# A change to a kernel

A Trainium2 kernel in raw Bass. Each change is traced through the code before it is run; then its result is given, and at the end why.

## The inputs

From the reference program:

~~~python
kernel_name = 'mk_xattn_seq_d4_seqx_r4_3f62eb'
~~~

The reference program's inputs, by name, type and shape:

~~~text
x: float32 [8, 512, 256]
ctx_768: float32 [8, 64, 192]
L0_xattn_Wq1: float32 [256, 1024]
L0_xattn_Wk1: float32 [256, 1024]
L0_xattn_Wv1: float32 [256, 1024]
L0_xattn_Wo1: float32 [1024, 256]
L0_xattn_bo1: float32 [256]
L0_xattn_Wq2: float32 [256, 1024]
L0_xattn_Wk2: float32 [192, 1024]
L0_xattn_Wv2: float32 [192, 1024]
L0_xattn_Wo2: float32 [1024, 256]
L0_xattn_bo2: float32 [256]
L0_xattn_Wp: float32 [256, 2048]
L0_xattn_bp: float32 [2048]
L0_xattn_W2: float32 [1024, 256]
L0_xattn_b2: float32 [256]
L0_xattn_g1: float32 [256]
L0_xattn_be1: float32 [256]
L0_xattn_g2: float32 [256]
L0_xattn_be2: float32 [256]
L0_xattn_g3: float32 [256]
L0_xattn_be3: float32 [256]
L1_xattn_pre_w1: float32 [192, 256]
L1_xattn_pre_w2: float32 [256, 256]
L1_xattn_norm_w: float32 [4, 256]
L1_xattn_in_proj_w: float32 [4, 1024, 256]
L1_xattn_conv_w: float32 [4, 512, 4]
L1_xattn_conv_b: float32 [4, 512]
L1_xattn_x_proj_w: float32 [4, 48, 512]
L1_xattn_dt_proj_w: float32 [4, 512, 16]
L1_xattn_dt_proj_b: float32 [4, 512]
L1_xattn_A_log: float32 [4, 512, 16]
L1_xattn_D_param: float32 [4, 512]
L1_xattn_out_proj_w: float32 [4, 256, 512]
L1_xattn_final_norm_w: float32 [256]
L2_xattn_ln1_w: float32 [256]
L2_xattn_ln1_b: float32 [256]
L2_xattn_ln2_w: float32 [192]
L2_xattn_ln2_b: float32 [192]
L2_xattn_ln3_w: float32 [256]
L2_xattn_ln3_b: float32 [256]
L2_xattn_Wq: float32 [256, 256]
L2_xattn_Wkv: float32 [192, 512]
L2_xattn_Wproj: float32 [256, 256]
L2_xattn_bproj: float32 [256]
L2_xattn_W1: float32 [256, 1024]
L2_xattn_b1: float32 [1024]
L2_xattn_W2: float32 [1024, 256]
L2_xattn_b2: float32 [256]
L3_xattn_Wq: float32 [256, 256]
L3_xattn_bq: float32 [256]
L3_xattn_Wk: float32 [256, 192]
L3_xattn_bk: float32 [256]
L3_xattn_Wv: float32 [256, 192]
L3_xattn_bv: float32 [256]
L3_xattn_Wd: float32 [256, 256]
L3_xattn_bd: float32 [256]
L3_xattn_g_q: float32 [256]
L3_xattn_be_q: float32 [256]
L3_xattn_g_kv: float32 [192]
L3_xattn_be_kv: float32 [192]
~~~

## The kernel

This version passes the check below. Parts that the changes do not touch are left out, as marked.

~~~python
from contextlib import ExitStack
import concourse.bass as bass
from concourse import mybir
F32 = mybir.dt.float32
ALU = mybir.AluOpType
ACT = mybir.ActivationFunctionType
AX = mybir.AxisListType
P = 128
B, T, D, DC = 8, 512, 256, 192
PRE, S1 = 64, 576
KD = D // P
M = 64
# ... lines 13 to 15 left out
LAYERS, DI, DS, DTR, TAPS = 4, 512, 16, 16, 4
KI = DI // P
# ... lines 18 to 31 left out
class Count:
    def __init__(self, n=0):
        self.before, self.n = 0, n
    def __call__(self, ahead=0):
        return self.before + (self.n + ahead)
    def add(self, k=1):
        self.n += k
    def round(self, i, share, start=0):
        self.before, self.n = i * share + start, 0
class Core:
    def __init__(self, nc, ctx, dram):
        self.nc, self.ctx, self.dram = nc, ctx, dram
# ... lines 44 to 47 left out
        self.ident = sb("ident", [P, P])
        self.mean_d = sb("mean_d", [P, P])
        self.mean_c = sb("mean_c", [P, P])
        self.weights = [sb("weights0", [P, 8192]), sb("weights1", [P, 8192])]
        self.work = sb("work", [P, 25728])
        self.banks = ctx.enter_context(nc.psum_tensor("banks", [P, 8, 512], F32))
        self.lane_v, self.lane_s = self.banks[:, 6, :], self.banks[:, 7, :]
# ... lines 55 to 57 left out
        self.loaded = self.sem("loaded")
        self.w_loaded = [self.sem("w0_loaded"), self.sem("w1_loaded")]
        self.context_lanes, self.context_norm = Lanes(self, "context"), Norm(self, "context")
        self.w_count = [0, 0]
    def sem(self, name):
        return self.ctx.enter_context(self.nc.semaphore(name))
    def v(self, name, j=0, n=1):
        at = VEC[name][0] + j
# ... lines 66 to 77 left out
class Lanes:
    def __init__(self, core, stage):
        self.v_full, self.v_free = core.sem(f"{stage}_v_full"), core.sem(f"{stage}_v_free")
        self.s_full, self.s_free = core.sem(f"{stage}_s_full"), core.sem(f"{stage}_s_free")
class Norm:
    def __init__(self, core, stage):
        self.squared = core.sem(f"{stage}_squared")
# ... lines 85 to 87 left out
def load_weights(e, core, side, parts):
    for at, src in parts:
        rows, cols = src.shape
# ... lines 91 to 103 left out
        mm = e.matmul(core.lane_v[:, 0:N], mean[0:r, :], ap, start=(k == 0), stop=(k == len(x) - 1))
# ... lines 105 to 109 left out
    for k, (r, _) in enumerate(x):
        mm = e.matmul(core.lane_s[:, 0:N], mean[0:r, :], squared[0:r, k, :], start=(k == 0), stop=(k == len(x) - 1))
# ... lines 112 to 135 left out
    e.activation(std, lane, ACT.Exp, scale=-0.5).then_inc(ln.s_free, 1)
# ... lines 137 to 148 left out
    norm_scale_dve(e, core, nm, ln, S(), [r for r, _ in x], centred, std, out, g)
# ... lines 150 to 166 left out
def self_attention(core):
    at = 0
    normed, at = core.area(at, KD, T)
    centred, at = core.area(at, KD, T)
    squared, at = core.area(at, KD, T)
    std, at = core.area(at, T)
    q, at = core.area(at, 8, T)
    k_, at = core.area(at, 8, T)
    v_, at = core.area(at, 4, INNER)
    probs, at = core.area(at, 4, 2, T)
    probsT, at = core.area(at, 2, 4, T)
    nmax, at = core.area(at, 4, 2)
    sums, at = core.area(at, 4, 2)
    rsum, at = core.area(at, 4, 2)
    wq, wk, wv, wo = (wview(core, 0, 2048 * j, 2 if j < 3 else 8, INNER if j < 3 else D) for j in range(4))
    ln, nm = Lanes(core, "self"), Norm(core, "self")
    s_full = core.sem("self_scores")
# ... lines 184 to 190 left out
    rows = [P] * KD
# ... lines 192 to 195 left out
    with core.nc.Block() as block:
        @block.sync
        def _(e):
            d = core.dram
            load_weights(e, core, 1, [(0, d["L0_xattn_Wq2"]), (2048, d["L0_xattn_Wk2"]), (4096, d["L0_xattn_Wv2"]),
                                      (6144, d["L0_xattn_Wo2"])])
# ... lines 202 to 336 left out
        def _(e):
# ... lines 338 to 342 left out
            def body(b, more):
# ... lines 344 to 353 left out
                for h in range(H0 + LAG):
# ... lines 355 to 371 left out
                    if g >= 0 and g % 4 == 3:
                        e.wait_ge(ln.s_full, S(1))
                        e.activation(q[:, g // 2, :], core.lane_s, ACT.Copy).then_inc(ln.s_free, 1)
# ... lines 375 to 377 left out
                    if more and g == VARIANCE_HEAD + 1:
                        e.wait_ge(ln.s_full, S(1))
                        e.activation(core.lane_s, core.lane_s, ACT.Ln, bias=core.eps[:]).then_inc(nm.rstd, 1)
                        e.wait_ge(nm.rstd, 2 * b + 2)
                        e.activation(core.lane_s, core.lane_s, ACT.Exp, scale=-0.5).then_inc(nm.rstd, 1)
                        S.add()
                    if more and g == VARIANCE_HEAD + 4:
                        e.wait_ge(ln.s_free, s_done(b))
# ... lines 386 to 390 left out
        def _(e):
            with e.Fori(0, B) as b:
                for n in range(H0 * UNITS):
                    slot = n % (2 * UNITS)
                    e.wait_ge(rsum_ready, b * (H0 * UNITS) + (n + 1))
                    e.tensor_tensor(probs[:, slot], probs[:, slot], rsum[:, slot, :].unsqueeze(2).to_broadcast([P, 2, T]), ALU.mult) \
# ... lines 397 to 407 stand in the diff
            norm_pe(e, core, nm, ln, *counts(), nth, x, core.mean_c, squared, N)
        @block.vector
        def _(e):
            norm_dve(e, core, nm, ln, *counts(), nth, x, out, std, out, g, N)
        @block.scalar
        def _(e):
            e.preload_act_table_set("natural_log_exp_and_others")
            norm_act(e, core, nm, ln, *counts(), nth, CROWS, out, squared, std, out, be, N)
def cross_attention(core, name, side, weights, heads, width, norm, bias, ctx_norm, prefetch):
# ... lines 417 to 420 left out
    at = 0
    normed, at = core.area(at, KD, T)
    centred, at = core.area(at, KD, T)
    squared, at = core.area(at, KD, T)
    std, at = core.area(at, T)
    q, at = core.area(at, tiles, T)
    mixed, at = core.area(at, tiles, T)
    probs, at = core.area(at, QT, heads * M)
    probsT, at = core.area(at, chunks, T)
    kblk, at = core.area(at, tiles, hpt * M)
    vblk, at = core.area(at, chunks, P)
    kmask, at = core.area(at, hpt, M)
    vmask, at = core.area(at, per_tile, P)
    ctx2, at = core.area(at, 2, 2, M)
    rowmax, at = core.area(at, QT, heads)
# ... lines 436 to 442 stand in the diff
    ln, nm = Lanes(core, name), Norm(core, name)
    masks_ready, vmask_ready = core.sem(f"{name}_kmask"), core.sem(f"{name}_vmask")
    ctx_ready = core.sem(f"{name}_ctx_ready")
    s_full = core.sem(f"{name}_scores")
    max_done, shifted = core.sem(f"{name}_max"), core.sem(f"{name}_shifted")
    exp_done = core.sem(f"{name}_exp")
    sum_done, rsum_ready = core.sem(f"{name}_sum"), core.sem(f"{name}_rsum")
    p_ready = core.sem(f"{name}_probs")
    t_full = core.sem(f"{name}_t_full")
    tv_free, ts_free = core.sem(f"{name}_tv_free"), core.sem(f"{name}_ts_free")
# ... lines 453 to 460 left out
    rows = [P] * KD
# ... lines 462 to 466 left out
    with core.nc.Block() as block:
        @block.sync
        def _(e):
            prefetch(e)
        @block.gpsimd
        def _(e):
            e.memset(kmask, 1.0).then_inc(masks_ready, 1)
            e.wait_ge(masks_ready, 1)
            e.affine_select(out=kmask, in_=kmask, compare_op=ALU.is_ge, fill=0.0, base=0,
                            pattern=[[-width, hpt], [0, M]], channel_multiplier=1).then_inc(masks_ready, 1)
            e.wait_ge(masks_ready, 2)
            e.affine_select(out=kmask, in_=kmask, compare_op=ALU.is_ge, fill=0.0, base=width - 1,
                            pattern=[[width, hpt], [0, M]], channel_multiplier=-1).then_inc(masks_ready, 1)
            def bring_context(b):
                for j in range(2):
                    for k, r in enumerate(CROWS):
                        own = context[0:r, k, bass.ts(b, M)]
                        last = e.tensor_tensor(ctx2[0:r, k, j, :], own, core.one[0:r, 0:1].to_broadcast([r, M]), ALU.mult)
                last.then_inc(ctx_ready, 1)
            bring_context(0)
            def body(b, earlier, more):
                if more:
                    e.wait_ge(ln.v_free, v_start(b))
                    bring_context(b + 1)
                for t in range(QT):
                    view = probs[:, t, :].rearrange("p (h m) -> p h m", h=heads)
                    e.wait_ge(rsum_ready, b * QT + (t + 1))
                    e.tensor_tensor(view, view, rowsum[:, t, :].unsqueeze(2).to_broadcast([P, heads, M]), ALU.mult) \
                        .then_inc(p_ready, 1)
            batches_apart(e, body)
# ... lines 497 to 655 left out
        def _(e):
            V, S = Count(), Count()
            e.preload_act_table_set("natural_log_exp_and_others")
            norm_act(e, core, nm, ln, V, S, 0, rows, centred, squared, std, normed, norm[1], T)
            def body(b, earlier, more):
                S.round(b, S_SHARE, 1)
                for m in range(1, tiles, 2):
                    e.wait_ge(ln.s_full, S(1))
                    e.activation(q[:, m, :], core.lane_s, ACT.Copy, scale=width ** -0.5).then_inc(ln.s_free, 1)
                    S.add()
                for i in range(QT):
                    e.wait_ge(shifted, b * QT + (i + 1))
                    e.activation(probs[:, i, :], probs[:, i, :], ACT.Exp).then_inc(exp_done, 1)
                    if more and i == 1:
                        norm_square_act(e, nm, ln, v_done(b), rows, centred, squared)
                for t in range(QT):
                    e.wait_ge(t_full, b * QT + (t + 1))
                    e.activation(probsT[:, 4:8, t * P:(t + 1) * P],
                                 banks[:, T_BANK[t] + 1, :].rearrange("p (c q) -> p c q", c=4), ACT.Copy).then_inc(ts_free, 1)
                    if more and t == 0:
                        norm_root_act(e, core, nm, ln, S, b + 1, std, T)
                for m in range(1, tiles, 2):
                    e.wait_ge(ln.s_full, S(1))
                    e.activation(mixed[:, m, :], out_bank(m), ACT.Copy).then_inc(ln.s_free, 1)
                    S.add()
                if more:
                    norm_bias_act(e, core, nm, b + 1, rows, normed, norm[1])
            batches_apart(e, body)
def cross_attention_0(core):
    d = core.dram
# ... lines 686 to 692 stand in the diff
    squared, at = core.area(at, KD, T)
    std, at = core.area(at, T)
    hidden, at = core.area(at, 8, T)
    gate, at = core.area(at, 2, T)
    ln, nm = Lanes(core, name), Norm(core, name)
    gelu_done = core.sem(f"{name}_gelu")
    V_SHARE, S_SHARE = (1 + 8 + 2, 1 + 8) if gated else (1 + 4 + 2, 1 + 4)
# ... lines 700 to 704 left out
    nth = lambda i: sum(which == groups[i][0] for which, _ in groups[:i])
    bank = lambda i: core.banks[:, 2 * groups[i][0] + nth(i) % 2, :]
    MEAN_AT, VARIANCE_AT = len(groups) // 4, len(groups) // 2
    before = lambda lane, i: sum(which == lane for which, _ in groups[:i])
    v_done = lambda b: b * V_SHARE + (1 + before(0, MEAN_AT) + 1)
    s_done = lambda b: b * S_SHARE + (1 + before(1, VARIANCE_AT) + 1)
    rows = [P] * KD
    with core.nc.Block() as block:
# ... lines 713 to 718 stand in the diff
            e.wait_ge(core.w_loaded[side], core.w_count[side])
            norm_pe(e, core, nm, ln, V, S, 0, x_in(0), core.mean_d, squared, T)
            def body(b, more):
# ... lines 722 to 738 left out
                e.wait_ge(ln.s_free, S())
# ... lines 740 to 781 left out
        def _(e):
# ... lines 783 to 785 left out
            def body(b, more):
                V.round(b, V_SHARE, 1)
                S.round(b, S_SHARE, 1)
                for i, (which, m) in enumerate(groups):
# ... lines 790 to 796 left out
                    if which == 1:
                        e.wait_ge(ln.s_full, S(1))
# ... lines 799 to 804 left out
                        e.activation(to, bank(i), ACT.Gelu, bias=core.v(b1, m)).then_inc(ln.s_free, 1)
                        S.add()
                    else:
                        V.add()
                        if not gated:
                            e.wait_ge(ln.v_free, V())
                            e.activation(hidden[:, m, :], hidden[:, m, :], ACT.Gelu).then_inc(gelu_done, 1)
                if more:
                    norm_bias_act(e, core, nm, b + 1, rows, normed, norm[1])
            batches(e, body)
# ... lines 815 to 821 stand in the diff
def feed_forward_2(core):
    feed_forward(core, "ff2", 0, wview(core, 0, 2048, 2, HID), wview(core, 0, 4096, 8, D), ("l3w", "l3b"), "b1", "b2_2", False,
                 lambda e: None)
def load_second(e, core):
    d = core.dram
    kv = d["L2_xattn_Wkv"]
    load_weights(e, core, 0, [(0, d["L2_xattn_Wq"]), (512, kv[:, 0:D]), (1024, kv[:, D:2 * D]), (1536, d["L2_xattn_Wproj"]),
# ... lines 829 to 832 left out
def last_attention(core):
    at = 0
    normed, at = core.area(at, KD, T)
    centred, at = core.area(at, KD, T)
    squared, at = core.area(at, KD, T)
    std, at = core.area(at, T)
    context, at = core.area(at, 2, B * M)
    q, at = core.area(at, KD, T)
    kT, at = core.area(at, KD, M)
    v_, at = core.area(at, D)
    ctx1, at = core.area(at, 2, M)
    probs, at = core.area(at, 4, M)
    probsT, at = core.area(at, T)
    mixed, at = core.area(at, KD, T)
# ... lines 847 to 853 stand in the diff
    s_full = core.sem(f"{name}_scores")
    max_done, shifted = core.sem(f"{name}_max"), core.sem(f"{name}_shifted")
    exp_done = core.sem(f"{name}_exp")
    sum_done, rsum_ready, p_ready = core.sem(f"{name}_sum"), core.sem(f"{name}_rsum"), core.sem(f"{name}_probs")
    t_full, t_free = core.sem(f"{name}_t_full"), core.sem(f"{name}_t_free")
# ... lines 859 to 861 left out
    rows = [P] * KD
# ... lines 863 to 865 left out
    with core.nc.Block() as block:
        @block.gpsimd
        def _(e):
            def bring_context(b):
                for k, r in enumerate(CROWS):
                    own = context[0:r, k, bass.ts(b, M)]
                    last = e.tensor_tensor(ctx1[0:r, k, :], own, core.one[0:r, 0:1].to_broadcast([r, M]), ALU.mult)
                last.then_inc(ctx_ready, 1)
            bring_context(0)
            with e.Fori(0, B - 1) as b:
                e.wait_ge(ln.v_free, b * V_SHARE + V_BEFORE)
                bring_context(b + 1)
# ... lines 878 to 987 left out
        def _(e):
            V, S = Count(), Count()
            e.preload_act_table_set("natural_log_exp_and_others")
            norm_act(e, core, nm, ln, V, S, 0, rows, centred, squared, std, normed, "beq", T)
            def body(b, more):
                S.round(b, S_SHARE, S_BEFORE)
                e.wait_ge(ln.s_full, S(1))
                e.activation(q[:, 1, :], core.lane_s, ACT.Identity, bias=core.v("bq", 1)).then_inc(ln.s_free, 1)
                S.add()
                e.wait_ge(shifted, b + 1)
                e.activation(probs, probs, ACT.Exp).then_inc(exp_done, 1)
                if more:
                    norm_square_act(e, nm, ln, v_done(b), rows, centred, squared)
                    norm_root_act(e, core, nm, ln, S, b + 1, std, T)
                e.wait_ge(ln.s_full, S(1))
                e.activation(mixed[:, 1, :], core.lane_s, ACT.Identity, bias=core.v("bv", 1)).then_inc(ln.s_free, 1)
                S.add()
                if more:
                    norm_bias_act(e, core, nm, b + 1, rows, normed, "beq")
            batches(e, body)
TC = 512
CHUNKS = B * S1 // TC
# ... lines 1010 to 1020 left out
STEP_GROUPS = PAIRS_N + KI
FAR = 1e25
# ... lines 1023 to 1029 stand in the diff
    return layer_of(a, layer).rearrange("(k p) n -> p k n", p=P)
def part(core, at, k, n):
    return core.weights[1][:, at:at + k * n].rearrange("p (k n) -> p k n", k=k)
def conv_part(core, j):
    return part(core, CONV_AT + j * KD * DI, KD, DI)
def layer_vec(core, first, last):
# ... lines 1036 to 1047 stand in the diff
def load_middle(e, core, layer):
    e.dma_start(part(core, XW_AT, KI, 48), tiled(core.dram["x_w"], layer)).then_inc(core.middle_loaded, 16)
    e.dma_start(core.weights[1][0:DTR, DTW_AT:DTW_AT + DI], layer_of(core.dram["dt_w"], layer)).then_inc(core.middle_loaded, 16)
# ... lines 1051 to 1068 stand in the diff
            load_weights(e, core, 0, [(6144, core.dram["L1_xattn_pre_w1"]), (6656, core.dram["L1_xattn_pre_w2"])])
        @block.tensor
        def _(e):
            e.wait_ge(core.w_loaded[0], core.w_count[0])
            for m in range(KD):
                e.wait_ge(ln.s_free, m)
                for k, r in enumerate(CROWS):
                    mm = e.matmul(core.lane_s, w1[0:r, k, m * P:(m + 1) * P], core.C[0:r, k, :], start=(k == 0), stop=(k == 1))
                mm.then_inc(ln.s_full, 1)
            e.wait_ge(ln.s_free, KD)
            for m in range(KD):
                e.wait_ge(ln.v_free, m)
                for k in range(KD):
                    mm = e.matmul(core.lane_v, w2[:, k, m * P:(m + 1) * P], hidden[:, k, :], start=(k == 0), stop=(k == KD - 1))
                mm.then_inc(ln.v_full, 1)
        @block.scalar
        def _(e):
            for m in range(KD):
                e.wait_ge(ln.s_full, m + 1)
                e.activation(hidden[:, m, :], core.lane_s, ACT.Silu).then_inc(ln.s_free, 1)
        @block.vector
        def _(e):
            for m in range(KD):
                e.wait_ge(ln.v_full, m + 1)
                e.tensor_copy(core.X[:, m, :, 0:PRE], core.lane_v.rearrange("p (b t) -> p b t", b=B)).then_inc(ln.v_free, 1)
def val(N, per, off):
    l, j = N
    return l * (BODIES * per) + (j * per + off)
def table(*names):
    return {name: i for i, name in enumerate(names)}
# ... lines 1099 to 1111 left out
def mamba(core):
    at = 0
    ring, at = core.area(at, RING, 2, TC)
    dt_rep, at = core.area(at, 2, 2, TC)
    u_rep, at = core.area(at, 2, 2, TC)
    x, at = core.area(at, 2, KI, TC)
    z, at = core.area(at, 2, KI, TC)
    dt, at = core.area(at, KI, TC)
    u, at = core.area(at, KI, TC)
    normed, at = core.area(at, 2, KD, TC + TAPS - 1)
    xdbl, at = core.area(at, TC)
    state, at = core.area(at, UN)
    decay, at = core.area(at, UN)
    decay_next, at = core.area(at, UN)
    fold, at = core.area(at, 64)
    zero, at = core.area(at, 1)
    log_1, at = core.area(at, 1)
    far, at = core.area(at, 2)
    tiny, at = core.area(at, 1)
    scrap, at = core.area(at, 24)
    bc = core.weights[0][:, 0:SP_ * 2 * TC].rearrange("p (a c t) -> p a c t", a=SP_, c=2)
    w = core.weights[1]
    z_w, x_w, out_w = part(core, ZW_AT, KD, DI), part(core, XW_AT, KI, 48), part(core, OUT_AT, KI, D)
    dt_w = w[0:DTR, DTW_AT:DTW_AT + DI]
    conv_w = [conv_part(core, j) for j in range(TAPS)]
# ... lines 1137 to 1139 left out
    ybank = [banks[:, 4, :], banks[:, 5, :]]
    lane_v, lane_s = core.lane_v, core.lane_s
    lanes = (lane_v, lane_s)
    X = core.X.rearrange("p k b t -> p k (b t)")
    chunk = lambda c: X[:, :, (c % CHUNKS) * TC:(c % CHUNKS + 1) * TC]
    scratch = core.nc.dram_tensor("mamba_bc", (2, 2, DS, TC), F32, kind="Internal").ap()
    ln = Lanes(core, "mamba")
# ... lines 1147 to 1153 stand in the diff
    u_done, kept, saved, magnitude, soft = S("u_done"), S("kept"), S("saved"), S("magnitude"), S("soft")
    rep_in = [S("rep_in0"), S("rep_in1")]
    da_full, fed, scanned, prod_d, prod_q, summed = S("da_full"), S("fed"), S("scanned"), S("prod_d"), S("prod_q"), S("summed")
    gated = S("gated")
    y_full, y_free, y_added = S("y_full"), S("y_free"), S("y_added")
# ... lines 1159 to 1198 left out
    def project_dt(e, N, pair):
        for t in (2 * pair + pair, 2 * pair + 1 - pair):
            if t in (0, 3):
                e.wait_ge(ln.s_free, s_before(N, f"H{t}"))
                e.matmul(lane_s, dt_w[:, t * P:(t + 1) * P], xdbl[0:DTR, :], start=True, stop=True).then_inc(ln.s_full, 1)
# ... lines 1204 to 1216 left out
    def late_pe(e, N, j, c, xi, nb, gone):
# ... lines 1218 to 1220 left out
            if j == E_AT[3][half]:
                project_x(e, 3, half, c + 1, lane_v, nb, ln.v_full)
# ... lines 1223 to 1235 stand in the diff
            e.wait_ge(silu, val(N, 2, 4))
        if j in G_AT:
            for k in (0, 1) if j == G_AT[0] else (2, 3):
                mm = e.matmul(lane_s[0:48, :], x_w[:, k, :], xi[:, k, :], start=(k == 0), stop=(k == KI - 1))
            if j == G_AT[1]:
                mm.then_inc(ln.s_full, 1)
# ... lines 1242 to 1244 left out
        if j == PE_F[2]:
            if N[1] >= 0:
                e.wait_ge(gated, gated_at(N, 0))
            project_z(e, N, 2, ybank[0], nb).then_inc(y_full, 1)
        if j == PE_F[1]:
            if N[1] >= 0:
                e.wait_ge(gated, gated_at(N, 1))
            else:
                e.wait_ge(y_added, 1)
            project_z(e, N, 1, ybank[1], nb).then_inc(y_full, 1)
# ... lines 1255 to 1257 left out
        if j == PE_F[3]:
            if N[1] >= 0:
                e.wait_ge(gated, gated_at(N, 2))
# ... lines 1261 to 1306 left out
        at = slice(2 * pair, 2 * pair + 2)
# ... lines 1308 to 1380 left out
    def early_act(e, N, i, c, xe, nb, nb_before):
# ... lines 1382 to 1391 left out
        if i == E_OUT[0]:
            e.wait_ge(ln.s_full, s_at(N, "E0"))
            e.activation(xe[:, 0, :], lane_s, ACT.Identity, bias=lv("conv_b", 0)).then_inc(ln.s_free, 1)
# ... lines 1395 to 1399 left out
            last = e.scalar_tensor_tensor(out=nb[:, k, TAPS - 1:], in0=chunk(c + 2)[:, k, :], scalar=lv("norm", k), in1=lane_v,
                                          op0=ALU.mult, op1=ALU.mult)
            if k == 1:
                last.then_inc(ln.v_free, 1)
    def gate(e, N, k, zi):
# ... lines 1405 to 1407 left out
        e.tensor_tensor(zi[:, k, :], ybank[k % 2], zi[:, k, :], ALU.mult).then_inc(gated, 1)
# ... lines 1409 to 1416 left out
    def soft_finish(e, N, t):
        e.wait_ge(soft, soft_at(N, t, 2))
        e.scalar_tensor_tensor(out=dt[:, t, :], in0=dt[:, t, :], scalar=0.0, in1=banks[:, soft_slot(t) + 1, :],
# ... lines 1420 to 1432 stand in the diff
        if h == 1:
            last.then_inc(prod_d, 1)
    def next_decay_act(e):
        e.activation(decay_next, layer_vec(core, "A_log", "A_log"), ACT.Exp).then_inc(decay_exp, 1)
    def bound_decay(e):
        e.tensor_tensor(decay_next, decay_next, tiny.to_broadcast([P, UN]), ALU.add).then_inc(decay_ready, 1)
    def times_x(e, N, pair, xi, c):
        e.wait_ge(soft, soft_at(N, 2 * pair + 1, 3))
        at = slice(2 * pair, 2 * pair + 2)
        e.tensor_tensor(u[:, at, :], dt[:, at, :], xi[:, at, :], ALU.mult).then_inc(u_done, 1)
# ... lines 1443 to 1460 stand in the diff
    def spread_dt(e, k):
        s = k % 2
# ... lines 1463 to 1470 left out
    def store_bc(e, N, b):
        e.wait_ge(ln.s_free, s_at(N, "G"))
        e.dma_start(scratch[b].rearrange("c s t -> (c s) t"), xdbl[DTR:DTR + 2 * DS, :]).then_inc(bc_stored, 16)
    def load_bc(e, N, a, q, b):
        e.dma_start(bc[64 * q:64 * q + 64, a, :, :], scratch[b][:, 2 * a + q, :].partition_broadcast(64)).then_inc(bc_ready[a // 2], 16)
    with core.nc.Block() as block:
        @block.sync
        def _(e):
            store_bc(e, (0, -1), 0)
            e.wait_ge(bc_stored, 16)
            e.wait_ge(u_done, KI)
# ... lines 1482 to 1526 left out
            e.wait_ge(core.first_loaded, FIRST_LOAD * (LAYERS + 1))
            e.wait_ge(core.z_loaded, Z_LOAD * (LAYERS + 1))
            e.wait_ge(core.middle_loaded, MIDDLE_LOAD * (LAYERS + 1))
            e.wait_ge(core.out_loaded, OUT_LOAD * (LAYERS + 1))
        @block.tensor
# ... lines 1532 to 1538 stand in the diff
            e.wait_ge(core.middle_loaded, MIDDLE_LOAD)
            e.wait_ge(core.out_loaded, OUT_LOAD)
            for j in range(PAIRS_N):
                late_pe(e, (0, -1), j, -1, x[:, 0], normed[:, 0], z[:, 0])
                early_pe(e, (0, -1), j, -1, normed[:, 1])
            e.matmul(ybank[1], core.ident[:], z[:, 1, 0, :], start=True, stop=True).then_inc(summed, 1)
            with e.Fori(0, LAYERS // 2) as l:
                for n in range(BODIES):
                    N, c = (l, n), n % CHUNKS
                    layer = l * 2 + n // CHUNKS
                    for j in range(PAIRS_N):
                        k, a = j // SP_, j % SP_
                        if a == 0:
                            if c == 0 and j == 0:
# ... lines 1553 to 1559 stand in the diff
                            e.wait_ge(core.z_loaded, layer * Z_LOAD + 2 * Z_LOAD)
                        if c == 1 and j == min(PE_B):
                            e.wait_ge(core.out_loaded, layer * OUT_LOAD + 2 * OUT_LOAD)
# ... lines 1563 to 1572 left out
            e.wait_ge(gated, gated_at(previous(N), KI - 1))
            for m in range(KD):
                for k in range(KI):
                    mm = e.matmul(lanes[1 - m], out_w[:, k, m * P:(m + 1) * P], z[:, (BODIES - 1) % 2, k, :], start=(k == 0), stop=(k == KI - 1))
                mm.then_inc((ln.s_full, ln.v_full)[m], 1)
        @block.vector
        def _(e):
# ... lines 1580 to 1585 stand in the diff
            e.memset(scrap[:, 1:2], 0.0).then_inc(prod_d, 1)
            e.memset(scrap[:, 2:3], 0.0).then_inc(prod_d, 1)
            e.memset(scrap[:, 3:4], 0.0).then_inc(gated, 1)
            for i in range(RING - 1):
                e.memset(scrap[:, 4 + i:5 + i], 0.0).then_inc(summed, 1)
            e.wait_ge(core.first_loaded, FIRST_LOAD)
# ... lines 1592 to 1642 left out
            for m in range(KD):
                e.wait_ge((ln.s_full, ln.v_full)[m], (s_at(previous(N), "E2"), v_at(previous(N), "E1"))[m] + 1)
                xc = chunk(CHUNKS - 1)[:, m, :]
                e.tensor_tensor(xc, xc, lanes[1 - m], ALU.add)
        @block.scalar
        def _(e):
# ... lines 1649 to 1659 left out
            with e.Fori(0, LAYERS // 2) as l:
                for n in range(BODIES):
# ... lines 1662 to 1668 left out
                    for i in range(UN):
# ... lines 1670 to 1677 left out
                        if c == CHUNKS - 1 and i == H_OUT[0]:
                            e.wait_ge(core.middle_loaded, layer * MIDDLE_LOAD + 2 * MIDDLE_LOAD)
                        if c == CHUNKS - 2 and i == E_OUT[0]:
                            e.wait_ge(core.first_loaded, layer * FIRST_LOAD + 2 * FIRST_LOAD)
                        late_act(e, N, n, i, c, x[:, (n + 1) % 2], z[:, (n + 1) % 2], z[:, n % 2])
                        early_act(e, N, i, c, x[:, n % 2], normed[:, n % 2], normed[:, (n + 1) % 2])
                        if c == CHUNKS - 1 and i == 41:
                            next_decay_act(e)
        @block.gpsimd
# ... lines 1687 to 1695 stand in the diff
            bound_decay(e)
            for pair in range(2):
                times_x(e, (0, -1), pair, x[:, 0], 0)
            with e.Fori(0, LAYERS // 2) as l:
                for n in range(BODIES):
                    N, c = (l, n), n % CHUNKS
                    layer = l * 2 + n // CHUNKS
                    for j in range(PAIRS_N):
                        k, a = j // SP_, j % SP_
                        if k == 0:
                            e.wait_ge(bc_ready[a // 2], val(N, 64, 64))
                        if a == 0:
                            e.wait_ge(rep_in[k % 2], rep_at(N, k))
                        e.wait_ge(summed, val(N, PAIRS_N, j + 1))
                        e.tensor_tensor(ring_pair(n, j), u_rep[:, k % 2], bc[:, a, 0, :].unsqueeze(1).to_broadcast([P, 2, TC]), ALU.mult) \
                            .then_inc(fed, 1)
                        q = j - BEHIND
                        if q >= 0 and by_pool(q):
# ... lines 1714 to 1724 stand in the diff
                    if c == CHUNKS - 1:
                        e.wait_ge(core.middle_loaded, layer * MIDDLE_LOAD + 2 * MIDDLE_LOAD)
                        build_diag(e)
                        e.wait_ge(decay_exp, layer + 2)
                        bound_decay(e)
SET_UP = 6
def final_norm(core):
    squared, _ = core.area(0, 2, KD, T)
    full, logged, rooted = core.sem("final_full"), core.sem("final_logged"), core.sem("final_rooted")
    squared_ready, scaled = core.sem("final_squared"), core.sem("final_scaled")
# ... lines 1735 to 1738 left out
        def _(e):
            load_second(e, core)
        @block.tensor
        def _(e):
            for b in range(B):
                e.wait_ge(squared_ready, b + 1)
                if b >= 2:
                    e.wait_ge(scaled, b - 1)
                for k in range(KD):
                    mm = e.matmul(lane(b), core.mean_d[:], squared[:, b % 2, k, :], start=(k == 0), stop=(k == KD - 1))
                mm.then_inc(full, 1)
        @block.scalar
        def _(e):
            e.preload_act_table_set("natural_log_exp_and_others")
            for b in range(2):
                e.activation(squared[:, b], x_in(b), ACT.Square).then_inc(squared_ready, 1)
            for b in range(B):
                e.wait_ge(full, b + 1)
                e.activation(lane(b), lane(b), ACT.Ln, bias=core.eps[:]).then_inc(logged, 1)
                if b + 2 < B:
                    e.activation(squared[:, b % 2], x_in(b + 2), ACT.Square).then_inc(squared_ready, 1)
                e.wait_ge(logged, b + 1)
                e.activation(lane(b), lane(b), ACT.Exp, scale=-0.5).then_inc(rooted, 1)
        @block.vector
        def _(e):
            for b in range(B):
                e.wait_ge(rooted, b + 1)
                for k in range(KD):
                    x = core.X[:, k, b, PRE:S1]
                    last = e.scalar_tensor_tensor(out=x, in0=x, scalar=core.v("final", k), in1=lane(b), op0=ALU.mult, op1=ALU.mult)
                last.then_inc(scaled, 1)
CONSTS = 6
LOADS = 16 * 5
def start(core):
    d = core.dram
    c_ready = core.const_ready
    with core.nc.Block() as block:
        @block.sync
        def _(e):
            e.dma_start(core.vec[:], d["vec"]).then_inc(core.loaded, 16)
            for k in range(KD):
                e.dma_start(core.X[:, k, :, PRE:S1], d["xT"][k * P:(k + 1) * P]).then_inc(core.loaded, 16)
            load_weights(e, core, 0, [(0, d["L0_xattn_Wq1"]), (2048, d["L0_xattn_Wk1"]), (4096, d["L0_xattn_Wv1"]),
                                      (6144, d["L0_xattn_Wo1"])])
            e.dma_start(core.C[:, 0, :], d["ctxT"][0:P]).then_inc(core.loaded, 16)
            e.dma_start(core.C[0:DC - P, 1, :], d["ctxT"][P:DC]).then_inc(core.loaded, 16)
        @block.gpsimd
        def _(e):
            e.memset(core.mean_d[:], 1.0 / D).then_inc(c_ready, 1)
            e.memset(core.mean_c[:], 1.0 / DC).then_inc(c_ready, 1)
            e.memset(core.eps[:], EPS).then_inc(c_ready, 1)
            e.memset(core.ident[:], 0.0).then_inc(c_ready, 1)
            e.memset(core.one[:], 1.0).then_inc(c_ready, 1)
            e.wait_ge(c_ready, 5)
# ... lines 1793 to 1805 stand in the diff
    with ExitStack() as ctx:
        core = Core(nc, ctx, dram)
# ... lines 1808 to 1849 left out
def kernel(**inputs):
# ... lines 1851 to 1854 left out
    dram = {n: nc.dram_tensor(f"in_{n}", a.shape, F32, kind="ExternalInput").ap() for n, a in arrays.items()}
# ... lines 1856 to 1859 left out
~~~

## The check

Each version is built for the chip and then run in the instruction-level simulator with its race detector on. The run must end, and the outputs must be finite and agree with the reference within bounds. A version can fail by a data race, a semaphore race, a deadlock, NaN or inf, wrong values, a read of memory that it has not written, or a refusal by the build. The simulator fills memory that was never written with NaN and refuses most reads of bytes that still belong to an earlier tile. The race detector takes semaphore waits and drains, with what follows from them, as order. Queue order serves between TensorE's matmuls and transposes, except in the row-tile case below; on another engine it does not order a compute instruction's write after an earlier compute instruction's read, whatever the distance. It also counts as data races, when nothing orders them, two engines on one PSUM bank and 32-partition quadrant, reads included; two matmuls from different row tiles of one tiling mode into one bank and quadrant; and two Pool instructions in which different Q7 cores both read or both write the same 16 partitions, the cores being counted from each operand's start partition. A wait on an engine's compute instruction covers its earlier compute instructions. Most reads of SBUF or PSUM bytes last written under another tensor's name are refused, padding included.

## Change 1, to the kernel above

~~~diff
--- before.py
+++ after.py
@@ -397,11 +397,11 @@
                         .then_inc(p_ready, 1)
 def lanes_of(core, ln, V, S):
     return ((core.lane_v, ln.v_free, ln.v_full, V), (core.lane_s, ln.s_free, ln.s_full, S))
-def norm_context(core, nth, g, be, out, squared, std):
+def norm_context(core, nth, g, be, out, squared, std, used=0):
     ln, nm = core.context_lanes, core.context_norm
     x = [(r, core.C[0:r, k, :]) for k, r in enumerate(CROWS)]
     N = B * M
-    counts = lambda: (Count(nth), Count(nth))
+    counts = lambda: (Count(nth + used), Count(nth + used))
     with core.nc.Block() as block:
         @block.tensor
         def _(e):
@@ -436,7 +436,7 @@
     rowsum, at = core.area(at, QT, heads)
     if ctx_norm:
         context, at = core.area(at, 2, B * M)
-        norm_context(core, 0, ctx_norm[0], ctx_norm[1], context, squared, std)
+        norm_context(core, 0, ctx_norm[0], ctx_norm[1], context, squared, std, used=KD)
     else:
         context = core.C
     wq, wk, wv, wo = (wview(core, side, c, r, n) for c, r, n in weights)
@@ -686,7 +686,7 @@
     cross_attention(core, "cross0", 1, [(0, 2, INNER), (2048, 2, INNER), (4096, 2, INNER), (6144, 8, D)], H0, DH0,
                     ("g2", "be2"), "bo2", None,
                     lambda e: load_weights(e, core, 0, [(0, d["L0_xattn_Wp"]), (4096, d["L0_xattn_W2"])]))
-def feed_forward(core, name, side, w1, w2, norm, b1, b2, gated, prefetch):
+def feed_forward(core, name, side, w1, w2, norm, b1, b2, gated, prefetch, beside=None):
     at = 0
     normed, at = core.area(at, KD, T)
     centred, at = core.area(at, KD, T)
@@ -713,6 +713,10 @@
         @block.sync
         def _(e):
             prefetch(e)
+        @block.gpsimd
+        def _(e):
+            if beside:
+                beside(e)
         @block.tensor
         def _(e):
             V, S = Count(), Count()
@@ -815,7 +819,7 @@
 def feed_forward_0(core):
     d = core.dram
     feed_forward(core, "ff0", 0, wview(core, 0, 0, 2, 2048), wview(core, 0, 4096, 8, D), ("g3", "be3"), "bp", "b2_0", True,
-                 lambda e: load_mamba(e, core, 0))
+                 lambda e: load_mamba(e, core), lambda e: fold_taps(e, core))
 def cross_attention_2(core):
     cross_attention(core, "cross2", 0, [(0, 2, D), (512, 2, D), (1024, 2, D), (1536, 2, D)], 16, 16,
                     ("l1w", "l1b"), "bproj", ("l2w", "l2b"), lambda e: load_last(e, core))
@@ -847,7 +851,7 @@
     rowmax, at = core.area(at, 4)
     rowsum, at = core.area(at, 4)
     name = "last"
-    norm_context(core, 1, "gkv", "bekv", context, squared, std)
+    norm_context(core, 1, "gkv", "bekv", context, squared, std, used=KD)
     wq, wk, wv, wd = (wview(core, 1, 512 * j, 2, D) for j in range(4))
     ln, nm = Lanes(core, name), Norm(core, name)
     ctx_ready = core.sem(f"{name}_ctx_ready")
@@ -1023,7 +1027,7 @@
 TINY = 1e-22
 LW = {"norm": (0, 2), "conv_b": (2, 4), "dt_b": (6, 4), "D": (10, 4), "A_log": (14, 64)}
 NLW = 78
-CONV_AT, ZW_AT, XW_AT, DTW_AT, OUT_AT, VEC_AT, DIAG_AT, ROW_AT = 0, 4096, 5120, 5312, 5824, 6848, 6928, 7440
+CONV_AT, ZW_AT, XW_AT, DTW_AT, OUT_AT, VEC_AT, DIAG_AT, DIAG_END = 0, 4096, 5120, 5312, 5824, 6848, 6928, 7440
 def layer_of(a, layer):
     return a[bass.ds(layer, 1)].rearrange("l r n -> (l r) n")
 def tiled(a, layer):
@@ -1036,12 +1040,36 @@
     return core.weights[1][:, VEC_AT + LW[first][0]:VEC_AT + LW[last][0] + LW[last][1]]
 def vec_from(core, layer, first, last):
     return layer_of(core.dram["layer_vec"], layer)[:, LW[first][0]:LW[last][0] + LW[last][1]]
+def fold_part(core, layer, j):
+    at = FOLD_AT + layer % 2 * (TAPS * KD * DI + DI) + j * KD * DI
+    return core.work[:, at:at + KD * DI].rearrange("p (k n) -> p k n", k=KD)
+def fold_row(core, layer):
+    at = FOLD_AT + layer % 2 * (TAPS * KD * DI + DI) + TAPS * KD * DI
+    return core.work[:, at:at + DI]
+def load_raw(e, core, layer):
+    rows = core.dram["conv_rows"][layer]
+    e.dma_start(fold_part(core, layer, TAPS - 1), core.dram["in_w"][layer].rearrange("(k p) n -> p k n", p=P)[:, :, 0:DI]) \
+        .then_inc(core.taps_raw[layer % 2], 16)
+    for j in range(TAPS - 1):
+        e.dma_start(fold_part(core, layer, j)[:, 0, :], rows[j, :].partition_broadcast(P)).then_inc(core.taps_raw[layer % 2], 16)
+    e.dma_start(fold_row(core, layer), rows[TAPS - 1, :].partition_broadcast(P)).then_inc(core.taps_raw[layer % 2], 16)
+def fold_taps(e, core):
+    for layer in range(LAYERS):
+        raw, taps = fold_part(core, layer, TAPS - 1), [fold_part(core, layer, j) for j in range(TAPS - 1)]
+        e.wait_ge(core.taps_raw[layer % 2], RAW_LOAD * (layer // 2 + 1))
+        for tap in taps:
+            e.tensor_tensor(tap[:, 1, :], raw[:, 1, :], tap[:, 0, :], ALU.mult).then_inc(core.taps_folded, 1)
+        e.wait_ge(core.taps_folded, layer * 7 + 3)
+        for tap in taps:
+            e.tensor_tensor(tap[:, 0, :], raw[:, 0, :], tap[:, 0, :], ALU.mult).then_inc(core.taps_folded, 1)
+        e.wait_ge(core.taps_folded, layer * 7 + 6)
+        e.tensor_tensor(raw, raw, fold_row(core, layer).unsqueeze(1).to_broadcast([P, KD, DI]), ALU.mult).then_inc(core.taps_folded, 1)
+def store_taps(e, core, layer):
+    at = FOLD_AT + layer % 2 * (TAPS * KD * DI + DI)
+    e.wait_ge(core.taps_folded, 7 * (layer + 1))
+    e.dma_start(core.taps[layer], core.work[:, at:at + TAPS * KD * DI]).then_inc(core.taps_stored, 16)
 def load_first(e, core, layer):
-    rows = layer_of(core.dram["conv_rows"], layer)
-    e.dma_start(conv_part(core, TAPS - 1), tiled(core.dram["in_w"], layer)[:, :, 0:DI]).then_inc(core.first_loaded, 16)
-    for j in range(TAPS - 1):
-        e.dma_start(conv_part(core, j)[:, 0, :], rows[j, :].partition_broadcast(P)).then_inc(core.first_loaded, 16)
-    e.dma_start(core.weights[1][:, ROW_AT:ROW_AT + DI], rows[TAPS - 1, :].partition_broadcast(P)).then_inc(core.first_loaded, 16)
+    e.dma_start(core.weights[1][:, CONV_AT:CONV_AT + TAPS * KD * DI], layer_of(core.taps, layer)).then_inc(core.first_loaded, 16)
     e.dma_start(layer_vec(core, "norm", "conv_b"), vec_from(core, layer, "norm", "conv_b")).then_inc(core.first_loaded, 16)
 def load_z(e, core, layer):
     e.dma_start(part(core, ZW_AT, KD, DI), tiled(core.dram["in_w"], layer)[:, :, DI:]).then_inc(core.z_loaded, 16)
@@ -1051,18 +1079,30 @@
     e.dma_start(layer_vec(core, "dt_b", "A_log"), vec_from(core, layer, "dt_b", "A_log")).then_inc(core.middle_loaded, 16)
 def load_out(e, core, layer):
     e.dma_start(part(core, OUT_AT, KI, D), tiled(core.dram["out_w"], layer)).then_inc(core.out_loaded, 16)
-FIRST_LOAD, Z_LOAD, MIDDLE_LOAD, OUT_LOAD = 96, 16, 48, 16
-def load_mamba(e, core, _):
+FIRST_LOAD, Z_LOAD, MIDDLE_LOAD, OUT_LOAD, RAW_LOAD = 32, 16, 48, 16, 80
+FOLD_AT = 9216
+def load_mamba(e, core):
     core.first_loaded, core.middle_loaded = core.sem("first_loaded"), core.sem("middle_loaded")
     core.out_loaded, core.z_loaded = core.sem("out_loaded"), core.sem("z_loaded")
-    load_first(e, core, 0)
+    core.taps_raw = [core.sem("taps_raw0"), core.sem("taps_raw1")]
+    core.taps_folded, core.taps_stored = core.sem("taps_folded"), core.sem("taps_stored")
+    core.taps = core.nc.dram_tensor("mamba_taps", (LAYERS, P, TAPS * KD * DI), F32, kind="Internal").ap()
+    for layer in range(2):
+        load_raw(e, core, layer)
     load_z(e, core, 0)
     load_middle(e, core, 0)
     load_out(e, core, 0)
+    for layer in range(LAYERS):
+        store_taps(e, core, layer)
+        e.wait_ge(core.taps_stored, 16 * (layer + 1))
+        if layer == 0:
+            load_first(e, core, 0)
+        if layer + 2 < LAYERS:
+            load_raw(e, core, layer + 2)
 def prepend(core):
     w1, w2 = wview(core, 0, 6144, 2, D), wview(core, 0, 6656, 2, D)
     hidden, _ = core.area(0, KD, B * M)
-    ln = Lanes(core, "pre")
+    ln = core.context_lanes
     with core.nc.Block() as block:
         @block.sync
         def _(e):
@@ -1147,7 +1187,7 @@
     S = lambda name: core.sem(f"mamba_{name}")
     set_up = S("set_up")
     decay_exp, decay_ready, decay_set = S("decay_exp"), S("decay_ready"), S("decay_set")
-    folded, diag_ready = S("folded"), S("diag_ready")
+    diag_ready = S("diag_ready")
     squared_ready, rstd, silu = S("squared"), S("rstd"), S("silu")
     bc_stored = S("bc_stored")
     bc_ready = [S(f"bc_ready{a}") for a in range(SP_ // 2)]
@@ -1223,13 +1263,19 @@
         if j == PE_B[1]:
             if N[1] >= 0:
                 e.wait_ge(gated, gated_at(previous(N), KI - 1))
-            for k in range(KI):
-                mm = e.matmul(ybank[1], out_w[:, k, P:D], gone[:, k, :], start=(k == 0), stop=(k == KI - 1))
+            if N[1] >= 0:
+                for k in range(KI):
+                    mm = e.matmul(ybank[1], out_w[:, k, P:D], gone[:, k, :], start=(k == 0), stop=(k == KI - 1))
+            else:
+                mm = e.matmul(ybank[1][:, 0:2], core.ident[:], core.ident[:, 0:2], start=True, stop=True)
             mm.then_inc(y_full, 1)
         if j == PE_B[0]:
             e.wait_ge(ln.s_free, s_before(N, "B0"))
-            for k in range(KI):
-                mm = e.matmul(lane_s, out_w[:, k, 0:P], gone[:, k, :], start=(k == 0), stop=(k == KI - 1))
+            if N[1] >= 0:
+                for k in range(KI):
+                    mm = e.matmul(lane_s, out_w[:, k, 0:P], gone[:, k, :], start=(k == 0), stop=(k == KI - 1))
+            else:
+                mm = e.matmul(lane_s[:, 0:2], core.ident[:], core.ident[:, 0:2], start=True, stop=True)
             mm.then_inc(ln.s_full, 1)
         if j == G_AT[0]:
             e.wait_ge(ln.s_free, s_before(N, "G"))
@@ -1420,13 +1466,13 @@
                                op0=ALU.max, op1=ALU.add).then_inc(soft, 1)
     RESIDUAL = (19, 17)
     def residual(e, N, m, c):
-        xc = chunk(c + CHUNKS - 1)[:, m, :]
+        xc = chunk(c + CHUNKS - 1)[:, m, :] if N[1] >= 0 else scrap[:, 18 + 2 * m:20 + 2 * m]
         if m == 0:
             e.wait_ge(ln.s_full, s_at(N, "B0"))
-            e.tensor_tensor(xc, xc, lane_s, ALU.add).then_inc(ln.s_free, 1)
+            e.tensor_tensor(xc, xc, lane_s if N[1] >= 0 else lane_s[:, 0:2], ALU.add).then_inc(ln.s_free, 1)
         else:
             e.wait_ge(y_full, y_at(N, "B1"))
-            e.tensor_tensor(xc, xc, ybank[1], ALU.add).then_inc(y_added, 1)
+            e.tensor_tensor(xc, xc, ybank[1] if N[1] >= 0 else ybank[1][:, 0:2], ALU.add).then_inc(y_added, 1)
     def times_c(e, N, n, j, h):
         i = 2 * j + h
         last = e.tensor_tensor(ring_pair(n, j)[:, h, :], banks[:, slot_of(i), :], bc[:, j % SP_, 1, :], ALU.mult)
@@ -1443,18 +1489,6 @@
         e.wait_ge(u_done, u_done_at(N, pair, 1))
         p = reset_of(c)
         e.tensor_tensor(scrap[:, 12:14] if p is None else dt[:, at, p], far, core.one[:, 0:2], ALU.mult).then_inc(u_done, 1)
-    def fold_taps(e, layer, third):
-        raw = conv_w[TAPS - 1]
-        for j in range(TAPS - 1) if third < 2 else ():
-            if third == 0:
-                e.tensor_tensor(conv_w[j][:, 1, :], raw[:, 1, :], conv_w[j][:, 0, :], ALU.mult).then_inc(folded, 1)
-            else:
-                if j == 0:
-                    e.wait_ge(folded, layer * 7 + 3)
-                e.tensor_tensor(conv_w[j][:, 0, :], raw[:, 0, :], conv_w[j][:, 0, :], ALU.mult).then_inc(folded, 1)
-        if third == 2:
-            e.wait_ge(folded, layer * 7 + 6)
-            e.tensor_tensor(raw, raw, w[:, ROW_AT:ROW_AT + DI].unsqueeze(1).to_broadcast([P, KD, DI]), ALU.mult).then_inc(folded, 1)
     def build_diag(e):
         e.tensor_tensor(diag, core.ident[:].unsqueeze(1).to_broadcast([P, KI, P]),
                         layer_vec(core, "D", "D").unsqueeze(2).to_broadcast([P, KI, P]), ALU.mult).then_inc(diag_ready, 1)
@@ -1532,7 +1566,6 @@
         def _(e):
             e.wait_ge(set_up, SET_UP)
             e.wait_ge(core.first_loaded, FIRST_LOAD)
-            e.wait_ge(folded, 7)
             for j in range(PAIRS_N):
                 early_pe(e, (0, -2), j, -2, normed[:, 0])
             e.wait_ge(core.z_loaded, Z_LOAD)
@@ -1553,7 +1586,7 @@
                                 e.wait_ge(diag_ready, layer + 1)
                             y_start(e, N, k, x[:, n % 2])
                         if c == CHUNKS - 2 and j == E_AT[0][0]:
-                            e.wait_ge(folded, layer * 7 + 14)
+                            e.wait_ge(core.first_loaded, layer * FIRST_LOAD + 2 * FIRST_LOAD)
                         if c == CHUNKS - 1 and j == G_AT[0]:
                             e.wait_ge(core.middle_loaded, layer * MIDDLE_LOAD + 2 * MIDDLE_LOAD)
                         if c == CHUNKS - 1 and j == min(PE_F):
@@ -1580,6 +1613,7 @@
             e.memset(state, 0.0).then_inc(set_up, 1)
             e.memset(z, 0.0).then_inc(set_up, 1)
             e.memset(zero, 0.0).then_inc(set_up, 1)
+            e.memset(scrap[:, 18:22], 0.0)
             e.memset(far, FAR).then_inc(set_up, 1)
             e.memset(tiny, TINY).then_inc(set_up, 1)
             e.tensor_tensor(fold, core.ident[:, 0:64], core.ident[:, 64:128], ALU.add).then_inc(set_up, 1)
@@ -1687,9 +1721,6 @@
         def _(e):
             e.wait_ge(set_up, SET_UP)
             e.memset(scrap[:, 11:12], 0.0).then_inc(fed, 1)
-            e.wait_ge(core.first_loaded, FIRST_LOAD)
-            for third in range(3):
-                fold_taps(e, 0, third)
             e.wait_ge(core.middle_loaded, MIDDLE_LOAD)
             build_diag(e)
             e.wait_ge(decay_exp, 1)
@@ -1714,11 +1745,6 @@
                             e.wait_ge(kept, prod_q_at(N, q))
                             e.tensor_tensor(ring_pair(n, q), ring_pair(n, q), bc[:, q % SP_, 1, :].unsqueeze(1).to_broadcast([P, 2, TC]), ALU.mult) \
                                 .then_inc(prod_q, 1)
-                        for third in range(3):
-                            if c == CHUNKS - 2 and j == 17 + 2 * third:
-                                if third == 0:
-                                    e.wait_ge(core.first_loaded, layer * FIRST_LOAD + 2 * FIRST_LOAD)
-                                fold_taps(e, layer + 1, third)
                         for pair in range(2):
                             if j == (26, 31)[pair]:
                                 times_x(e, N, pair, x[:, (n + 1) % 2], c + 1)
@@ -1793,13 +1819,13 @@
             e.affine_select(out=core.ident[:], in_=core.ident[:], compare_op=ALU.not_equal, fill=1.0, base=0,
                             pattern=[[-1, P]], channel_multiplier=1).then_inc(c_ready, 1)
 def finish(core, out):
-    stored = core.sem("stored")
+    stored, before = core.loaded, LOADS
     with core.nc.Block() as block:
         @block.sync
         def _(e):
             for k in range(KD):
                 e.dma_start(out[k * P:(k + 1) * P], core.X[:, k, :, PRE:S1]).then_inc(stored, 16)
-            e.wait_ge(stored, 16 * KD)
+            e.wait_ge(stored, before + 16 * KD)
 STAGES = [self_attention, cross_attention_0, feed_forward_0, prepend, mamba, final_norm, cross_attention_2, feed_forward_2,
           last_attention]
 def build(nc, dram, out):
~~~

### Trace

1. Hunks in order.
   - `norm_context` gains `used`; counts on the context `Lanes` start at `nth + used`. Both callers pass `used=KD` (2).
   - `feed_forward` gains `beside` and a Pool body.
   - `feed_forward_0` passes `fold_taps`.
   - `ROW_AT` is renamed `DIAG_END`.
   - New `fold_part`, `fold_row`, `load_raw`, `fold_taps` and `store_taps` use `core.work` from 9216, the DRAM tensor `mamba_taps`, and `taps_raw`, `taps_folded`, `taps_stored`.
   - `load_first` becomes two DMAs and `FIRST_LOAD` 32.
   - `prepend` uses `core.context_lanes`.
   - In mamba, `folded` and the Pool fold go; the PE waits on `first_loaded`; the prologue's B0 and B1 matmuls and `residual` shrink to two columns, on `scrap[:, 18:22]`, with a new memset.
   - `finish` counts on `core.loaded`.

2. Shared lanes. Is some context count off by the new user? The context users in `STAGES` order are `prepend`, `cross_attention_2` (nth 0) and `last_attention` (nth 1). `prepend` runs m = 0, 1 on each lane and waits from 0: `e.wait_ge(ln.s_free, m)`, `e.wait_ge(ln.s_full, m + 1)`, and the same for v. It leaves all four at 2. The old starts Count(0) and Count(1) show one trip per lane per call. The new starts are 2 and 3, so `cross_attention_2` waits for full 3 and `last_attention` for full 4. The `Norm` semaphores are still indexed by plain `nth`, and `prepend` does not touch them. `used=KD` closes this.

3. Space in `work` during `feed_forward_0`. The areas are 1024 + 1024 + 1024 + 512 + 4096 + 1024 = 8704 columns, below 9216. One slot is 4*2*512 + 512 = 4608, so two slots end at 18432, below 25728. Does another engine in the block write there? No printed area reaches it. The block before is finished, and `prepend` uses columns 0 to 1023 only.

4. `load_raw` and its count. It issues one DMA for raw, three for taps and one for the row: 5*16 = 80 = `RAW_LOAD`. `taps_raw[0]` reaches 80 for layer 0 and 160 for layer 2, and `RAW_LOAD * (layer // 2 + 1)` gives 80 and 160. Could layer 2's increments fill layer 0's wait? `load_raw(2)` is issued only after `taps_stored` >= 16, which follows `taps_folded` >= 7, which follows the Pool's wait for 80. No.

5. `fold_taps`, layer 0. Three products write `tap[:, 1, :]` from `raw[:, 1, :]` and `tap[:, 0, :]`; the wait for 3 precedes the in-place write of `tap[:, 0, :]`. The wait for 6 precedes the in-place write of `raw`. Layer 1 runs at 7+3 and 7+6, layer 3 at 24 and 27. Every operand starts at partition 0, so each Q7 core stays on its own 16 partitions, and all are SBUF, as the Trainium skill requires of GpSimd. Every byte read was loaded: `[:, 0, :]` of taps 0 to 2, both halves of raw, and the row.

6. `store_taps`. For layer 0 it waits for 7, then stores 4096 columns: taps 0 to 2 with both halves, then raw as j = 3. That is the order of `conv_part` from `CONV_AT`. Does `load_raw(2)` overwrite slot 0 while it is read? The Pool's reads are behind 7, the store's read behind `taps_stored` >= 16. For layer 1 the values are 14 and 32, and then `load_raw(3)`. The last wait is for 64, so all stores have landed before sync leaves the block.

7. `load_first(0)` reads `taps[0]` after the wait for 16. The Trainium skill says a DMA that reads what another wrote needs that completion wait, and it is there. Its destination `weights[1][:, 0:4096]` belongs to side 1, last used by `cross_attention_0`; `feed_forward_0` works on side 0. Circular wait? Sync issues raw loads 0 and 1 before its first wait, and the Pool needs only those for layers 0 and 1. Layer 2's load needs the fold and store of layer 0 only. No cycle. The new semaphores are defined in the sync body, which stands before the Pool body; `prepend` already uses `w_count` in that order.

8. `first_loaded` in mamba. Two DMAs give 32. The PE start waits for 32. In the loop it waits `layer * 32 + 64`: layer 0 gives 64, layer 3 gives 160. The tail waits 32*5 = 160. So a fifth load exists, while `mamba_taps` has four layers. Which index that load uses is in the left-out sync lines; no out-of-range index is shown.

9. Removed Pool fold: who now orders the conv weights? The PE waited for `folded`, which implied the load; now it waits for the load itself, which brings both halves folded. The ACT wait at `E_OUT[0]` stays and scales with `FIRST_LOAD`. Is the load held behind the old layer's PE reads? It overwrote raw and the first halves of the taps before too, under a sync wait in left-out lines; now it also writes the second halves, formerly written by the Pool after the load. `project_x` uses the taps, but its body is left out, so this stays a small open risk. The remaining Pool instructions have their own waits: `middle_loaded` for `build_diag`, `decay_exp` for `bound_decay`.

10. Prologue B1 and B0. With N = (0, -1) the PE multiplies `ident` by `ident[:, 0:2]` into two columns, `start=True`, and the increments are kept: `y_full` and `ln.s_full`. `residual` reads exactly `ybank[1][:, 0:2]` or `lane_s[:, 0:2]`, so no unwritten column is read. Does the nonzero identity reach X? The destination is now `scrap[:, 18:20]` or `[20:22]`, and the old code added zeros to X, so X keeps its value. The next `project_z` into `ybank[1]` still waits `y_added` 1.

11. Is the memset of `scrap[:, 18:22]` ordered before `residual`, on the same VectorE? The Trainium skill warns that a same-engine read after a write is not safe unaided. The memset has no increment, but `far`, `tiny` and `fold` come after it and raise `set_up` to 6; the PE waits `SET_UP` = 6, then raises `s_full` and `y_full`, on which `residual` waits. A wait on an engine's later compute instruction covers its earlier compute instructions, so the chain holds. Do other scrap slots collide? Total areas without the ring are 19241 columns, so RING is at most 6 and `4 + i` stops by column 8; 11 and 12 to 13 are the other printed ones.

12. `finish`. `LOADS` = 80 from five DMAs in `start`; two stores bring 112 = 80 + 32. The printed weight loads have `w_loaded` or mamba's own load semaphores, so the base holds. Semaphores drop by six (four `pre` lanes, `folded`, `stored`) and rise by four, so the limit is no closer.

13. Weighing. No printed line shows a fault. The riskiest new access is `load_first` overwriting whole conv weights for the next layer, with PE reads ahead of it; its guard is in left-out lines, while the read after it is closed by `e.wait_ge(core.first_loaded, layer * FIRST_LOAD + 2 * FIRST_LOAD)`. In `feed_forward_0`, slot reuse is closed by `e.wait_ge(core.taps_stored, 16 * (layer + 1))`. The forecast is a pass, with the remaining doubt on the fifth load's index and that guard.

Verdict before the run: it passes the check (chance of passing: 82 in 100).

### Result

The version passed the check. It also gave the right result on a Trainium2 chip.

## Why change 1 passed

A near version deadlocked:

~~~text
DeadlockException: Deadlock detected!
simulate(): machine quiescent with 25 timeline(s) still parked — deadlock:
  Core 0: PE waits for ACT, ACT waits for PE.
  The program has branches, so an instruction said to be still to come may never run.
  Core 0: PE is stuck at I-4700 (Matmult, kernel.py:1116): context_s_free (Sem107) is 0 and must be >= 1. ACT I-4715 (Activation, kernel.py:1128) would add 1, but ACT is stuck at it; 3 more instructions would add to it.
  Core 0: ACT is stuck at I-471
~~~

From that version to this one:

~~~diff
--- before.py
+++ after.py
@@ -437,5 +437,5 @@
     if ctx_norm:
         context, at = core.area(at, 2, B * M)
-        norm_context(core, 0, ctx_norm[0], ctx_norm[1], context, squared, std)
+        norm_context(core, 0, ctx_norm[0], ctx_norm[1], context, squared, std, used=KD)
     else:
         context = core.C
@@ -1103,5 +1103,5 @@
     w1, w2 = wview(core, 0, 6144, 2, D), wview(core, 0, 6656, 2, D)
     hidden, _ = core.area(0, KD, B * M)
-    ln, done = core.context_lanes, 1
+    ln = core.context_lanes
     with core.nc.Block() as block:
         @block.sync
@@ -1112,11 +1112,11 @@
             e.wait_ge(core.w_loaded[0], core.w_count[0])
             for m in range(KD):
-                e.wait_ge(ln.s_free, done + m)
+                e.wait_ge(ln.s_free, m)
                 for k, r in enumerate(CROWS):
                     mm = e.matmul(core.lane_s, w1[0:r, k, m * P:(m + 1) * P], core.C[0:r, k, :], start=(k == 0), stop=(k == 1))
                 mm.then_inc(ln.s_full, 1)
-            e.wait_ge(ln.s_free, done + KD)
+            e.wait_ge(ln.s_free, KD)
             for m in range(KD):
-                e.wait_ge(ln.v_free, done + m)
+                e.wait_ge(ln.v_free, m)
                 for k in range(KD):
                     mm = e.matmul(core.lane_v, w2[:, k, m * P:(m + 1) * P], hidden[:, k, :], start=(k == 0), stop=(k == KD - 1))
@@ -1125,10 +1125,10 @@
         def _(e):
             for m in range(KD):
-                e.wait_ge(ln.s_full, done + m + 1)
+                e.wait_ge(ln.s_full, m + 1)
                 e.activation(hidden[:, m, :], core.lane_s, ACT.Silu).then_inc(ln.s_free, 1)
         @block.vector
         def _(e):
             for m in range(KD):
-                e.wait_ge(ln.v_full, done + m + 1)
+                e.wait_ge(ln.v_full, m + 1)
                 e.tensor_copy(core.X[:, m, :, 0:PRE], core.lane_v.rearrange("p (b t) -> p b t", b=B)).then_inc(ln.v_free, 1)
 def val(N, per, off):
~~~

The place that could most easily break is the count on the shared context lanes. `prepend` now uses `ln = core.context_lanes`, and `STAGES` lists it before `cross_attention_2` and `last_attention`. It must therefore start from zero, and each later `norm_context` must start KD = 2 higher. `e.wait_ge(ln.s_free, m)` and `e.wait_ge(ln.s_full, m + 1)` do the first. `Count(nth + used)` with `used=KD` in both calls does the second, giving starts of 2 and 3.

The near version had `done = 1` in `prepend` and no `used=KD` in `cross_attention_2`, as if that norm came first. Its first PE matmul waited for `context_s_free` >= 1 while the value was 0. The next adder, ACT I-4715, likely sat at `e.wait_ge(ln.s_full, done + m + 1)`, so it needed 2 from that same PE. Neither could move. The message counts I-4715 and three more adders: two in `prepend` and, likely, one in each of the two norms, which fits the starts of 2 and 3.

The deciding rule comes from the code and the message: on a shared semaphore that nothing clears or lowers in between, a wait's start must equal the increments of the users that run earlier. The change also passed on a chip.

The trace in hindsight. The forecast was right. Step 2 decided it: it placed `prepend` first in `STAGES`, set its counts from zero, and derived full values 3 and 4 for the two norms. That is the fault the near version has and this one lacks. One detail is false: step 11 calls 11 and 12 to 13 the other printed scrap slots, but the vector prologue also writes `scrap[:, 1:2]`, `scrap[:, 2:3]` and `scrap[:, 3:4]`; these do not meet columns 18 to 21, so its conclusion holds. Recounting gives 8704 and 18432 columns, 80 for a raw load, 160 for the last first-load wait, 19241 columns without the ring, and six semaphores dropped against four added. Steps 8 and 9 rested on left-out sync lines: the index of the fifth load, and the wait before the next layer's load overwrites the conv weights. The pass leaves neither doubt standing for this version. Step 13 names that overwrite as riskiest, while the near version broke at the lane counts.

To carry over. When stages are made to share semaphores that were separate, and nothing clears or lowers them in between, list the users in execution order and check that each one's starting count equals the increments of all earlier users.
